# A change to a kernel

A Trainium2 kernel in Tile. Each change is traced through the code before it is run; then its result is given, and at the end why.

## The inputs

From the reference program:

~~~python
kernel_name = 'mk_flamingo_gated_d4_seqx_r4_766c80'
~~~

The reference program's inputs, by name, type and shape:

~~~text
x: float32 [4, 512, 512]
ctx_1024: float32 [4, 512, 256]
fside_BxSx2_0: float32 [4, 512, 2]
g_xattn: float32 [4]
g_ffn: float32 [4]
L0_xattn_Wq: float32 [512, 512]
L0_xattn_bq: float32 [512]
L0_xattn_Wk: float32 [256, 512]
L0_xattn_bk: float32 [512]
L0_xattn_Wv: float32 [256, 512]
L0_xattn_bv: float32 [512]
L0_xattn_Wkv_dca: float32 [256, 1024]
L0_xattn_bkv_dca: float32 [1024]
L0_xattn_qn_w: float32 [32]
L0_xattn_qn_b: float32 [32]
L0_xattn_kn_w: float32 [32]
L0_xattn_kn_b: float32 [32]
L0_xattn_kn_dca_w: float32 [32]
L0_xattn_kn_dca_b: float32 [32]
L0_xattn_Wo: float32 [512, 512]
L0_xattn_bo: float32 [512]
L0_ffn_up_weight: float32 [2048, 512]
L0_ffn_down_weight: float32 [512, 2048]
L0_ffn_up_scale: float32 [2048]
L0_ffn_down_scale: float32 [512]
L0_ffn_output_scale: float32 [1]
L1_xattn_Wq: float32 [128, 256]
L1_xattn_bq: float32 [128]
L1_xattn_Wk: float32 [128, 256]
L1_xattn_bk: float32 [128]
L1_ffn_weight: int8 [512, 512]
L1_ffn_w_scale: float32 [512, 1]
L1_ffn_bias: float32 [512]
L2_xattn_in_proj_w: float32 [512, 256]
L2_xattn_conv_w: float32 [512, 4]
L2_xattn_conv_b: float32 [512]
L2_xattn_x_proj_w: float32 [48, 512]
L2_xattn_dt_proj_w: float32 [512, 16]
L2_xattn_dt_proj_b: float32 [512]
L2_xattn_A_log: float32 [512, 16]
L2_xattn_D: float32 [512]
L2_ffn_gate_w: float32 [8, 512]
L2_ffn_w_gate: float32 [8, 512, 352]
L2_ffn_w_up: float32 [8, 512, 352]
L2_ffn_w_down: float32 [8, 352, 512]
L3_xattn_Wq: float32 [512, 512]
L3_xattn_Wkv: float32 [256, 1024]
L3_xattn_Wout: float32 [512, 512]
L3_xattn_bout: float32 [512]
L3_ffn_Wsh_up: float32 [2, 512, 256]
L3_ffn_Wsh_down: float32 [2, 256, 512]
L3_ffn_Wrt_up: float32 [16, 512, 256]
L3_ffn_Wrt_down: float32 [16, 256, 512]
L3_ffn_W_router: float32 [512, 16]
~~~

## The kernel

This version passes the check below. Parts that the changes do not touch are left out, as marked.

~~~python
import math
from contextlib import ExitStack, contextmanager
import concourse.bass as bass
import concourse.tile as tile
from concourse import mybir
from concourse.masks import make_identity
from concourse._compat import with_exitstack
F32 = mybir.dt.float32
BF16 = mybir.dt.bfloat16
F16 = mybir.dt.float16
I8 = mybir.dt.int8
I32 = mybir.dt.int32
# ... lines 13 to 16 left out
P = 128
NB = 4
S = 512
D = 512
DC = D // P
TB = S // P
NT = NB * TB
# ... lines 24 to 30 left out
            self.end()
        self.waiting.append((f, args))
    def end(self):
        for f, args in self.waiting:
            f(*args)
        self.waiting = []
class Net:
# ... lines 38 to 44 stand in the diff
            tc.tile_pool(name="rows", bufs=1, space=bass.MemoryType.DRAM)
        )
        self.gx = self.const.tile([P, 4], F32, name="gx")
        self.gf = self.const.tile([P, 4], F32, name="gf")
        nc.sync.dma_start(self.gx, a["g_xattn"].partition_broadcast(P))
        nc.sync.dma_start(self.gf, a["g_ffn"].partition_broadcast(P))
        self.x = []
        for b in range(NB):
            for t in range(b * TB, (b + 1) * TB):
                xt = self.const.tile([P, D], F32, name=f"x_{t}")
# ... lines 55 to 60 left out
        nc.gpsimd.affine_select(
            out=self.tri, in_=self.tri, pattern=[[1, P]], compare_op=ALU.is_gt, fill=0.0,
# ... lines 63 to 66 left out
        self.sorted = {}
        for name, blocks in (("s5", NT * 2 + 8), ("s7", NT * 2 + 16)):
            rows = [self.dp.tile([blocks * P, D], F32, name=f"{name}_{k}") for k in ("xs", "ys")]
            self.sorted[name] = (blocks, *rows)
# ... lines 71 to 78 left out
        nc.scalar.activation(self.gf, self.gf, AF.Tanh)
    @contextmanager
    def pools(self, **bufs):
        with ExitStack() as stack:
            for name, n in bufs.items():
                space = {"space": bass.MemoryType.PSUM} if name[0:2] == "ps" else {}
                p = self.tc.tile_pool(name=name, bufs=n, reuse_waits="tile", **space)
                setattr(self, name, stack.enter_context(p))
# ... lines 87 to 105 stand in the diff
            t, self.a["ctxT"][:, b * S : (b + 1) * S].rearrange("(c p) n -> p c n", p=P)
        )
        return t
    def w(self, name):
        return self.wp.tile([P, 2048], F32, tag="w", name=name)
    def u(self, name):
        return self.up.tile([P, 2048], F32, tag="u", name=name)
    def t(self, name):
        return self.tp.tile([P, 512], F32, tag="t", name=name)
# ... lines 115 to 129 left out
    def lnstats(self, name, tiles, key=""):
# ... lines 131 to 134 left out
        for i, x in enumerate(tiles):
# ... lines 136 to 139 left out
        nc.scalar.activation(rs, mv[:, :, 1], AF.Sqrt, bias=self.eps[1e-5])
        nc.vector.reciprocal(rs, rs)
        return mv, rs
    def ln(self, name, tiles, out=None):
# ... lines 144 to 146 left out
        for i, x in enumerate(tiles):
            xl = out[:, i, :] if out is not None else self.t(f"xl_{name}_{i}")
# ... lines 149 to 153 left out
    def lnT(self, name, b, out=None, room=None):
        nc = self.nc
        xl = self.ln(name, self.x[b * TB : (b + 1) * TB], out=out)
        xT = (room or self.u)(f"xT_{name}").rearrange("p (c n) -> p c n", c=DC)
        for c in range(DC):
# ... lines 159 to 162 left out
                )
            self.evict(c, xT[:, c, :], pt)
        return xT
    def transposed(self, name, src, dst, i=0):
        pt = self.mm(f"ptr_{name}")
        for c in range(4):
            self.nc.tensor.transpose(
# ... lines 170 to 204 stand in the diff
        LEAD = 12
        cxs = {0: self.context("s0", 0)}
        wkv = self.w("s0_wkv").rearrange("p (c n) -> p c n", c=CC)
        wq = self.w("s0_wq").rearrange("p (c n) -> p c n", c=DC)
        wd = self.u("s0_wd").rearrange("p (c n) -> p c n", c=CC)
        wo = self.w("s0_wo").rearrange("p (c n) -> p c n", c=DC)
        nc.sync.dma_start(wkv, a["s0_wkv"].rearrange("(c p) n -> p c n", p=P))
# ... lines 212 to 218 left out
        bo = self.bcast("s0_bo", a["s0_bo"])
        fixed = lambda name, shape, dtype=F32: self.gp.tile(shape, dtype, tag=name, name=name)
        bvs = fixed("s0_bvs", [P, 2, 4])
        for i, k in enumerate(("s0_bkv", "s0_bd")):
# ... lines 223 to 226 left out
        for i, k in enumerate(("qn_w", "qn_b", "kn_w", "kn_b", "kn_dca_w", "kn_dca_b")):
            nc.sync.dma_start(nw32[:, i : i + 1], a[k].rearrange("(p o) -> p o", o=1))
        rep = fixed("s0_rep", [HD, 4, HD])
        nc.vector.tensor_copy(
            rep, self.ident[0:HD, 0:HD].unsqueeze(1).to_broadcast([HD, 4, HD])
# ... lines 232 to 244 left out
        def centre(name, v):
# ... lines 246 to 251 left out
            nc.vector.tensor_tensor(v, v, st.unsqueeze(len(shape) - 1).to_broadcast(shape), op=ALU.add)
# ... lines 253 to 261 left out
        def normed(name, v, va, rows=P):
            nc.scalar.activation(va, va, AF.Sqrt, scale=1.0 / HD, bias=self.eps[1e-6][0:rows])
            nc.vector.reciprocal(va, va)
            nc.vector.tensor_tensor(
                v, v, va.unsqueeze(2).to_broadcast([rows, va.shape[1], HD]), op=ALU.mult
            )
        stats, made = {}, {}
        def pieces(b):
# ... lines 270 to 272 left out
            xs = self.x[b * TB : (b + 1) * TB]
            kT, qT = (self.kq.tile([P, 4, S], F32, tag=k, name=f"s0_{k}_{b}") for k in ("kT", "qT"))
            v4 = self.vp.tile([P, TB, D], F32, tag="v", name=f"s0_v_{b}")
# ... lines 276 to 281 left out
            def kv(k):
# ... lines 283 to 285 left out
                for i in range(2):
                    self.chain(
# ... lines 288 to 299 left out
            def turned(k, y, dst, wi):
# ... lines 301 to 305 left out
                for i in range(2):
                    lo = (2 * y + i) * P
                    nc.scalar.activation(
                        dst[:, :, lo : lo + P], pt[:, i], AF.Identity,
                        scale=nw[:, wi : wi + 1], bias=nw[:, wi + 1 : wi + 2],
                    )
            def xT(y):
                if y == 0:
                    mv, rs = stats[b]
                    room["xl"] = []
                    for i, x in enumerate(xs):
# ... lines 317 to 321 left out
                    room["xT"] = self.u(f"s0_xT_{b}").rearrange("p (c n) -> p c n", c=DC)
# ... lines 323 to 331 left out
            def query(y):
# ... lines 333 to 335 left out
                for i in range(2):
                    t = 2 * y + i
                    self.chain(
                        pq[:, i, :],
                        [(room["xT"][:, c, t * P : (t + 1) * P], wq[:, c, :]) for c in range(DC)],
                    )
                nc.vector.tensor_tensor(
                    room["q"][:, y * 1024 : (y + 1) * 1024].rearrange("p (i n) -> p i n", i=2),
                    pq,
                    bq.unsqueeze(1).to_broadcast([P, 2, 512]),
# ... lines 346 to 355 left out
            def short():
# ... lines 357 to 369 left out
                wide = lambda r: r.unsqueeze(2).to_broadcast([P, TB * H, ND])
# ... lines 371 to 395 left out
        def second():
# ... lines 397 to 406 left out
            self.chain(
# ... lines 408 to 432 left out
            for c in range(CC):
                nc.vector.tensor_copy(
                    cr[:, c], cd[:, c].unsqueeze(2).to_broadcast([P, NB, 8, ND])
# ... lines 436 to 438 left out
            for step, base, cm in ((-ND, 0, 1), (ND, ND - 1, -1)):
                nc.gpsimd.affine_select(
                    out=mask, in_=mask, pattern=[[0, 2], [step, 8], [0, HD]],
                    compare_op=ALU.is_ge, fill=0.0, base=base, channel_multiplier=cm,
                )
            vbd = fixed("s0_vbd", [P, NB, D])
            for b in range(NB):
                pv = self.sc(f"s0_pvd_{b}")[:, 0, :]
                self.chain(
                    pv,
# ... lines 449 to 453 left out
                nc.vector.tensor_tensor(vbd[:, b, :], pv, mask, op=ALU.mult)
            made["kbd"], made["vbd"] = kbd, vbd
        maxT = {}
        def maxima():
# ... lines 458 to 475 left out
            for b in range(NB):
                kT, qT = made[b][0:2]
                for g in range(4):
                    nmx = self.s(f"s0_nmx_{b}_{g}", 16, "s0_nmx")
                    for t in range(TB):
                        for y in range(2):
# ... lines 482 to 485 left out
                            parts = []
                            for i in range(2):
                                rows = slice(32 * (2 * y + i), 32 * (2 * y + i + 1))
                                parts.append((
# ... lines 490 to 494 left out
                            def after(ps=ps, nmx=nmx, at=4 * t + 2 * y):
# ... lines 496 to 500 left out
                                freed.append(i.ins)
                            yield parts, freed[-2:-1], after
# ... lines 503 to 506 left out
        def weigh(b, g, k, prs):
# ... lines 508 to 513 left out
            def part(out, lhs):
                parts = []
                for j in range(4):
                    h = slice((4 * g + j) * HD, (4 * g + j + 1) * HD)
                    parts.append((
                        out[HD * j : HD * (j + 1), :], lhs(h), prs[j // 2][0:n, j % 2, :], flags
                    ))
                self.together(parts)
# ... lines 522 to 533 left out
        def summed(b, g, r):
            pd = self.sc(f"s0_pd_{b}_{g}")[:, 0, :]
            nc.tensor.matmul(
                pd, lhsT=made["vbd"][:, b, g * P : (g + 1) * P], rhs=made[b][3][:, g // 2, :],
# ... lines 538 to 540 left out
            nc.vector.scalar_tensor_tensor(
                oTs[b, g], pd, bv[:, g : g + 1], r, op0=ALU.add, op1=ALU.add
# ... lines 543 to 546 left out
        def project(b, y):
            po = self.sc(f"s0_po_{b}_{y}")
            for i in range(2):
                ts = slice((2 * y + i) * P, (2 * y + i + 1) * P)
                self.chain(po[:, i, :], [(oTs[b, g][:, ts], wo[:, g, :]) for g in range(4)])
            for i in range(2):
                t = 2 * y + i
                r = self.t(f"s0_r_{b}_{t}")
                nc.vector.tensor_tensor(r, po[:, i, :], bo, op=ALU.add)
                self.residual(b * TB + t, r, self.gx[:, 0:1])
        def flush(what):
            last, what.waiting = what.waiting, []
            for f, args in last:
# ... lines 560 to 566 left out
        for _ in range(LEAD):
            parts, freed, after = next(beside)
            self.together(parts, freed)
            after()
        for b in range(NB):
# ... lines 572 to 575 left out
            for g in range(4):
                for k in range(TB):
                    n = min(P, M - k * P)
                    prs = [None, None]
                    for i in (1, 0):
                        pl = self.ps4.tile([P, 2, S], F32, tag="pl", name=f"pl_s0_{b}_{g}_{k}_{i}")
                        parts, less = [], []
                        for j in (2 * i, 2 * i + 1):
                            rows = slice(32 * j, 32 * (j + 1))
                            out = pl[0:n, j % 2, :]
                            parts.append((
# ... lines 587 to 593 left out
                        more, freed, after = next(beside, None) or ([], [], None)
                        self.together(parts + more, freed)
                        self.together(less)
# ... lines 597 to 599 left out
                        nc.scalar.activation(prs[i][0:n], pl[0:n], AF.Exp)
                        if after:
                            after()
                        flush((later, behind)[i])
                        if i == 1:
                            behind(weigh, b, g, k, prs, more=True)
                        slot += 1
                        while todo and (count - len(todo)) * room < slot * count:
                            todo.pop(0)()
            assert not todo
        while behind.waiting:
            flush(behind)
            flush(later)
    def residual(self, t, r, gate):
# ... lines 614 to 620 stand in the diff
        for c in range(DC):
            t = self.w(f"s1_wu_{c}")
            nc.sync.dma_start(t, a["s1_upT"][c * P : (c + 1) * P, :])
            nc.scalar.activation(t, t, AF.Sign)
            wu.append(t)
        wd = []
        for c in range(4):
# ... lines 628 to 632 left out
            nc.scalar.activation(t, t, AF.Sign)
            wd.append(v)
        us = self.s("s1_us", FC)
        nc.sync.dma_start(us, a["s1_us"].rearrange("(f p) -> p f", p=P))
        ds = self.bcast("s1_ds", a["s1_ds"])
        osc = self.s("s1_os", 1)
        nc.sync.dma_start(osc, a["s1_os"].partition_broadcast(P))
# ... lines 640 to 645 stand in the diff
            if f2 == 0:
                accs[i] = [self.mm(f"s1_acc_{i}_{t}") for t in range(HT)]
# ... lines 648 to 667 stand in the diff
                if i % 2 and f2 == 0 and b + 1 < NB:
                    xTs[b + 1] = self.lnT(f"s1_{b + 1}", b + 1)
# ... lines 670 to 678 stand in the diff
                    f = 2 * f2 + j
                    nc.scalar.activation(
# ... lines 681 to 687 stand in the diff
        wqk = self.w("s2_w")[:, 0 : CC * 256].rearrange("p (c n) -> p c n", c=CC)
        nc.sync.dma_start(wqk, a["s2_w"].rearrange("(c p) n -> p c n", p=P))
        bqk = self.s("s2_b", 2)
        nc.sync.dma_start(bqk, a["s2_b"].rearrange("(k p) -> p k", p=P))
        for b in range(NB):
            qk = []
            cx = self.context("s2", b)
            for i in range(2):
                pq = self.mm(f"s2_pq_{b}_{i}")
                self.chain(
# ... lines 698 to 707 left out
            for m in range(TB):
# ... lines 709 to 716 left out
                nc.scalar.activation(at, pe, AF.Exp, bias=nmx, accum_out=sm)
# ... lines 718 to 721 left out
            aside(2)
            for t in range(TB):
                po = self.mm(f"s2_po_{b}_{t}")
                self.chain(
                    po, [(xT[:, k, t * P : (t + 1) * P], aT[:, k, :]) for k in range(TB)]
                )
                self.residual(b * TB + t, po, self.gx[:, 1:2])
    def s3(self, aside):
        nc, a = self.nc, self.a
        MAGIC = 1.5 * 2.0**23
        w8 = self.wp.tile([P, DC, 128], I32, tag="w", name="s3_w8")
        nc.sync.dma_start(w8, a["s3_wT"].rearrange("(c p) n -> p c n", p=P))
        w = self.wp.tile([P, DC, 512], BF16, tag="w", name="s3_w")
        nc.vector.tensor_copy(w, w8.bitcast(I8))
        wsc = self.bcast("s3_wsc", a["s3_wsc"])
        bias = self.bcast("s3_bias", a["s3_bias"])
        for b in range(NB):
            xl = self.ln(f"s3_{b}", self.x[b * TB : (b + 1) * TB])
            aside(1)
# ... lines 741 to 748 left out
            for t in range(TB):
# ... lines 750 to 757 left out
                for c in range(DC):
# ... lines 759 to 763 left out
                self.chain(po, [(qT[:, c * P : (c + 1) * P], w[:, c, :]) for c in range(DC)])
# ... lines 765 to 769 left out
                nc.vector.tensor_tensor(h, r, bias, op=ALU.add)
                self.residual(b * TB + t, h, self.gf[:, 1:2])
    def states(self):
        nc, a = self.nc, self.a
        N, EC = 16, DC
# ... lines 775 to 777 left out
        wx = fixed("s4_wx", [P, EC, 3 * N])
        for i in range(3):
            nc.sync.dma_start(
                wx[:, :, i * N : (i + 1) * N],
                a["s4_xT"].rearrange("(c p) n -> p c n", p=P)[:, :, 32 * i : 32 * i + N],
            )
        wdt = fixed("s4_wdt", [N, 512])
        nc.sync.dma_start(wdt, a["s4_dtT"])
        cw = fixed("s4_cw", [P, EC, 4])
        nc.sync.dma_start(cw, a["s4_cw"].rearrange("(c p) k -> p c k", p=P))
        vec = fixed("s4_vec", [P, 3, EC])
        for i, k in enumerate(("s4_cb", "s4_dtb", "s4_D")):
            nc.sync.dma_start(vec[:, i, :], a[k].rearrange("(c p) -> p c", p=P))
        am = fixed("s4_A", [P, EC, N])
# ... lines 792 to 794 left out
        names = (("dl", 512), ("du", 512), ("u", 512), ("bc", 2 * N), ("y", 512))
        rows = [
            {k: self.dp.tile([n, S], F32, name=f"s4_{k}_{b}") for k, n in names} for b in range(NB)
        ]
        self.out4 = [r["y"] for r in rows]
        pre = lambda name: self.psb.tile([P, S], F32, tag="pre", name=f"s4_{name}")
        def pieces(b):
            part = lambda k, e: rows[b][k][e * P : (e + 1) * P, :]
            room = {}
            def channels(e):
                if e == 0:
                    room["cx"] = self.context("s4", b)
                    room["u"] = self.up.tile([P, EC, S], F32, tag="u4", name=f"s4_u_{b}", bufs=1)
                pi = pre(f"pi_{b}_{e}")
# ... lines 809 to 814 stand in the diff
                nc.scalar.copy(xp[:, 3 : S + 3], pi)
                xc = self.t(f"s4_xc_{b}_{e}")
                nc.vector.tensor_scalar(xc, xp[:, 0:S], cw[:, e, 0:1], None, op0=ALU.mult)
                for k in range(1, 4):
                    nc.vector.scalar_tensor_tensor(
                        xc, xp[:, k : S + k], cw[:, e, k : k + 1], xc, op0=ALU.mult, op1=ALU.add
                    )
                u = room["u"][:, e, :]
                nc.scalar.activation(u, xc, AF.Silu, bias=vec[:, 0, e : e + 1])
# ... lines 824 to 844 stand in the diff
                    nc.vector.scalar_tensor_tensor(z, z1, -1.0, z, op0=ALU.add, op1=ALU.subtract)
                for z1 in z1s:
                    nc.scalar.activation(z1, z1, AF.Ln)
                for e, v, z, z1 in zip(es, vs, zs, z1s):
                    nc.vector.tensor_tensor(z1, z1, z, op=ALU.subtract)
                    nc.vector.tensor_tensor(v, v, z1, op=ALU.add)
                    nc.sync.dma_start(part("dl", e), v)
                    nc.vector.tensor_tensor(z1, v, room["u"][:, e, :], op=ALU.mult)
                    nc.sync.dma_start(part("du", e), z1)
# ... lines 854 to 860 stand in the diff
                self.qp.tile([P, S], F32, tag=k, name=f"s4_{k}_{b}_{e}_{n}", bufs=bufs)
                for k, bufs in (("B", 4), ("C", 5), ("da", 2), ("h", 7))
            )
            db = self.psb.tile([P, S], F32, tag="db", name=f"s4_db_{b}_{e}_{n}")
            for t, i in ((br, n), (cr, N + n)):
                nc.sync.dma_start(t, rows[b]["bc"][i, :].partition_broadcast(P))
            nc.vector.tensor_tensor(db, br, du, op=ALU.mult)
# ... lines 868 to 871 left out
        def summed(n, hs, y):
            parts = []
            for i, h in enumerate(hs):
                for r in range(2):
                    at = r if i == 0 else 1 - r
                    k = slice(64 * r, 64 * (r + 1))
                    parts.append((
# ... lines 879 to 888 stand in the diff
                got = {}
                for k in ("dl", "du", "u"):
                    got[k] = self.qp.tile(
                        [P, S], F32, tag=f"r{k}", name=f"s4_r{k}_{b}_{e}", bufs=1 + (k != "u")
                    )
                    nc.sync.dma_start(got[k], rows[b][k][e * P : (e + 1) * P, :])
                y = self.psb.tile([P, 2, S], F32, tag="y", name=f"s4_y_{b}_{e}")
                waiting = []
                for n in range(0, N, 2):
# ... lines 898 to 901 left out
                    if todo and n % 6 == 2:
                        todo.pop(0)()
                    yield
# ... lines 905 to 908 left out
                nc.vector.scalar_tensor_tensor(
                    u, u, vec[:, 2, e : e + 1], y[:, 0, :], op0=ALU.mult, op1=ALU.add
# ... lines 911 to 913 left out
    def s4(self):
        nc = self.nc
        EC = DC
        for b in range(NB):
            y = self.w(f"s4_y4_{b}").rearrange("p (c n) -> p c n", c=EC)
            nc.sync.dma_start(y, self.out4[b].rearrange("(c p) n -> p c n", p=P))
            g4 = self.w(f"s4_g_{b}")
            g = g4.rearrange("p (c n) -> p c n", c=EC)
            self.ln(f"s4_{b}", self.x[b * TB : (b + 1) * TB], out=g)
            nc.scalar.activation(g4, g4, AF.Silu)
            for e in range(EC):
                nc.vector.tensor_tensor(g[:, e, :], g[:, e, :], y[:, e, :], op=ALU.mult)
            for t in range(TB):
                pt = self.mm(f"s4_pt_{b}_{t}")
                for e in range(EC):
# ... lines 929 to 931 left out
                self.residual(b * TB + t, pt, self.gx[:, 2:3])
    def top2(self, name, xl, wr, E, keep=None):
        nc = self.nc
        pr = self.mm(f"{name}_pr")
        for b in range(NB):
            xT = self.lnT(f"{name}_{b}", b, out=xl[b])
            if keep is not None:
                keep.append(xT)
            for t in range(b * TB, (b + 1) * TB):
                self.chain(
                    pr[:, t * E : (t + 1) * E],
                    [
                        (xT[:, c, (t % TB) * P : (t % TB + 1) * P], wr[:, c, :])
                        for c in range(DC)
# ... lines 946 to 948 left out
        wide = lambda v: v.unsqueeze(2).to_broadcast([P, NT, E])
# ... lines 950 to 952 left out
        down = down.unsqueeze(1).to_broadcast([P, NT, E])
        big = lambda k: self.sp.tile([P, NT * E], F32, tag=f"top_{k}", name=f"{name}_{k}", bufs=1)
        row = lambda k: self.sp.tile([P, NT], F32, tag=f"row_{k}", name=f"{name}_{k}", bufs=1)
        p, q = three(big("p")), three(big("q"))
        m = row("m")
# ... lines 958 to 964 left out
        for i in range(2):
            top = row(f"top{i}")
# ... lines 967 to 982 left out
    def places(self, name, hots, E):
        nc = self.nc
        blocks = self.sorted[name][0]
# ... lines 986 to 988 left out
        room = self.u(f"{name}_room")
        hot, keep, cnt, upto = (room[:, 256 * k : 256 * k + NT * E] for k in range(4))
        nc.vector.tensor_tensor(t3(hot), hots[0], hots[1], op=ALU.add)
        before = self.mm(f"{name}_before")[:, 0 : NT * E]
        inside = self.mm(f"{name}_inside")[:, 0 : NT * E]
        nc.tensor.matmul(before, lhsT=self.tri, rhs=hot, start=True, stop=True)
# ... lines 995 to 1012 left out
        js = tmp("js", blocks)
        nc.gpsimd.iota(
            js, pattern=[[1, blocks]], base=0, channel_multiplier=0,
            allow_small_or_imprecise_dtypes=True,
        )
        le = room[:, 1024 : 1024 + blocks * E].rearrange("p (j e) -> p j e", e=E)
        nc.vector.tensor_tensor(
            le,
            end.unsqueeze(1).to_broadcast([P, blocks, E]),
            js.unsqueeze(2).to_broadcast([P, blocks, E]),
            op=ALU.is_le,
        )
        of = tmp("of", blocks)
        nc.vector.tensor_reduce(of, le, axis=AX.X, op=ALU.add)
        ofi = self.sp.tile([P, blocks], I32, tag="pl_ofi", name=f"{name}_ofi", bufs=1)
        nc.vector.tensor_scalar(ofi, of, float(E - 1), None, op0=ALU.min)
        nc.vector.tensor_tensor(nb, end, nb, op=ALU.subtract)
        nc.vector.tensor_scalar(nb, nb, float(P), None, op0=ALU.mult)
        nc.vector.tensor_tensor(upto, upto, cnt, op=ALU.subtract)
        nc.vector.tensor_tensor(
            u3, u3, nb.unsqueeze(2).to_broadcast([P, E, NT]), op=ALU.add
# ... lines 1034 to 1046 left out
    def scatter(self, name, rows, places):
        nc, tc = self.nc, self.tc
        xs = self.sorted[name][1]
        done = []
        for t in range(NT):
            for ati in places:
                i = nc.gpsimd.indirect_dma_start(
                    out=xs,
# ... lines 1055 to 1058 left out
                for other in done:
                    tc.declare_no_dep(i.ins, other.ins, reason="no two scatters write the same row")
                done.append(i)
    def block(self, name, j):
        if j % 4 == 0:
            self.rows = self.u(f"{name}_xb_{j}").rearrange("p (k n) -> p k n", k=4)
            self.nc.gpsimd.dma_start(
                self.rows,
                self.sorted[name][1][j * P : (j + 4) * P, :].rearrange("(k p) n -> p k n", p=P),
            )
        xT = self.t(f"{name}_xbT_{j}").rearrange("p (c n) -> p c n", c=DC)
# ... lines 1070 to 1073 left out
    def put(self, name, j, po):
# ... lines 1075 to 1077 left out
        if j % 4 == 3:
            self.nc.gpsimd.dma_start(
                self.sorted[name][2][(j - 3) * P : (j + 1) * P, :].rearrange(
# ... lines 1081 to 1084 left out
    def gather(self, name, places, weights):
        nc = self.nc
        for t in range(NT):
            for i, (ati, w) in enumerate(zip(places, weights)):
                y = self.t(f"{name}_g_{t}_{i}")
                nc.gpsimd.indirect_dma_start(
                    out=y,
                    out_offset=None,
                    in_=self.sorted[name][2],
                    in_offset=bass.IndirectOffsetOnAxis(ap=ati[:, t : t + 1].bitcast(U32), axis=0),
                )
                self.residual(t, y, w[:, t : t + 1])
    def s5(self):
        nc, a = self.nc, self.a
        E, I = 8, 352
        parts = [(0, P), (P, P), (2 * P, I - 2 * P)]
        wr = self.const.tile([P, DC, E], F32, name="s5_wr")
# ... lines 1102 to 1108 left out
        wt = self.gated("s5", hots, tops, m, self.gf[:, 2:3])
        places, ofi = self.places("s5", hots, E)
        self.scatter("s5", [xl[t // TB][:, t % TB, :] for t in range(NT)], places)
        for j in range(self.sorted["s5"][0]):
            e = self.expert(ofi, j, E)
            one = bass.ds(e, 1)
            wg = self.w(f"s5_wg_{j}")[:, 0 : DC * I].rearrange("p (c n) -> p c n", c=DC)
            nc.sync.dma_start(wg, a["s5_wg"][one].rearrange("e (c p) n -> p (e c) n", p=P))
            wu = self.w(f"s5_wu_{j}")[:, 0 : DC * I].rearrange("p (c n) -> p c n", c=DC)
            nc.sync.dma_start(wu, a["s5_wu"][one].rearrange("e (c p) n -> p (e c) n", p=P))
# ... lines 1119 to 1127 left out
            for i, ww in enumerate((wg, wu)):
                for k, (lo, n) in enumerate(parts):
                    self.chain(
                        pg[0:n, i, k * P : (k + 1) * P],
                        [(ww[:, c, lo : lo + n], xT[:, c, :]) for c in range(DC)],
                    )
            g = self.t(f"g_s5_{j}")
            last = parts[2][1]
            for rows, cols in ((P, slice(0, 2 * P)), (last, slice(2 * P, 3 * P))):
                nc.scalar.activation(g[0:rows, cols], pg[0:rows, 0, cols], AF.Silu)
                nc.vector.tensor_tensor(
                    g[0:rows, cols], g[0:rows, cols], pg[0:rows, 1, cols], op=ALU.mult
                )
            po = self.mm(f"s5_po_{j}")
            self.chain(
                po, [(g[0:n, k * P : (k + 1) * P], wd[0:n, k, :]) for k, (_, n) in enumerate(parts)]
# ... lines 1144 to 1146 left out
    def s6(self):
        nc, a = self.nc, self.a
        H, HD = 32, 16
        wq = self.w("s6_wq").rearrange("p (c n) -> p c n", c=DC)
        wkv = self.w("s6_wkv").rearrange("p (c n) -> p c n", c=CC)
        wo = self.w("s6_wo").rearrange("p (c n) -> p c n", c=DC)
# ... lines 1153 to 1155 left out
        bo = self.bcast("s6_bo", a["s6_bo"])
# ... lines 1157 to 1165 left out
        for name, shift in (("cos", 0.25), ("sin", 0.0)):
            an = self.const.tile([P, NT * 8], F32, name=f"s6_{name}")
            v = an.rearrange("p (t k f) -> p t k f", k=2, f=4)
            for k in range(2):
                nc.vector.tensor_tensor(
                    v[:, :, k, :],
                    pos[:, :, k : k + 1].to_broadcast([P, NT, 4]),
                    fr.unsqueeze(1).to_broadcast([P, NT, 4]),
# ... lines 1174 to 1187 left out
        def rope(name, ps, t, fill):
            out = self.rp.tile([P, H, 32], F32, tag="r", name=f"rope_{name}")
            nc.gpsimd.memset(out[:, :, 16:32], 0.0)
            if fill:
                nc.gpsimd.memset(out[:, :, 16:17], fill)
            x = ps.rearrange("p (m h k) -> p m h k", m=2, h=H)
            cos, sin = (v[:, t, :].unsqueeze(1).to_broadcast([P, H, 8]) for v in trig)
# ... lines 1195 to 1223 left out
        def pieces(b):
# ... lines 1225 to 1231 left out
            xs = self.x[b * TB : (b + 1) * TB]
            room = {}
            cols = lambda k: slice(k * P, (k + 1) * P)
            def key(k):
                pkv = self.sc(f"s6_pkv_{b}_{k}")
                for i in range(2):
                    half = slice(512 * i, 512 * (i + 1))
                    self.chain(
                        pkv[:, i, :], [(cx[:, c, cols(k)], wkv[:, c, half]) for c in range(CC)]
# ... lines 1241 to 1245 left out
            def keyT(k):
                headsT(
                    f"s6k_{b}_{k}", room.pop(("k", k)),
                    lambda y, pt: nc.scalar.mul(kT[y][:, :, cols(k)], pt, HD**-0.5),
                )
            def xT(y):
                if y == 0:
                    mv, rs = stats[b]
                    room["xl"] = []
                    for i, x in enumerate(xs):
# ... lines 1256 to 1260 left out
                    room["xT"] = self.up.tile([P, DC, S], F32, tag="xT", name=f"s6_xT_{b}")
                pt = self.sc(f"s6_ptx_{b}_{y}")
                for i in range(2):
                    for t in range(TB):
                        nc.tensor.transpose(
                            pt[:, i, cols(t)], room["xl"][t][:, cols(2 * y + i)], self.ident
                        )
                nc.scalar.copy(room["xT"][:, 2 * y : 2 * y + 2, :], pt)
            def query(t):
                pq = self.mm(f"s6_pq_{b}_{t}")
                self.chain(pq, [(room["xT"][:, c, cols(t)], wq[:, c, :]) for c in range(DC)])
                room["q", t] = rope(f"q_{b}_{t}", pq, b * TB + t, None)
            def queryT(t):
                headsT(
                    f"s6q_{b}_{t}", room.pop(("q", t)),
                    lambda y, pt: nc.scalar.copy(qT[y][:, :, cols(t)], pt),
# ... lines 1277 to 1288 left out
        def maxima():
# ... lines 1290 to 1301 left out
            for b in range(NB):
                kT, qT = made[b][0:2]
                for g in range(8):
                    for t in range(TB):
                        for y in range(2):
# ... lines 1307 to 1310 left out
                            parts = []
                            for i in range(2):
                                rows = slice(32 * (2 * y + i), 32 * (2 * y + i + 1))
                                parts.append((
# ... lines 1315 to 1319 left out
                            def after(ps=ps, dst=top[g % 2][:, t, 2 * y : 2 * y + 2, 16:17]):
# ... lines 1321 to 1324 left out
                                freed.append(i.ins)
                            yield parts, freed[-2:-1], after
# ... lines 1327 to 1330 left out
        def flush(what):
            last, what.waiting = what.waiting, []
            for f, args in last:
                f(*args)
        def weigh(b, g, k, prs):
# ... lines 1336 to 1338 left out
            parts = []
            for j in range(4):
                h = 4 * g + j
                parts.append((
# ... lines 1343 to 1347 left out
            self.together(parts)
# ... lines 1349 to 1352 left out
        def norm(b, g, oT):
            if g == 0:
                o4s[b] = self.up.tile([P, TB, D], F32, tag="o", name=f"s6_o_{b}")
# ... lines 1356 to 1363 left out
            nc.vector.tensor_tensor(
                o4s[b][:, :, 64 * g : 64 * (g + 1)].rearrange("p t (h d) -> p t h d", d=HD),
                v[:, :, :, 0:16],
                ri.to_broadcast([P, TB, 4, HD]),
# ... lines 1368 to 1371 left out
        def project(b, t):
            oT = self.t(f"s6_oTT_{b}_{t}").rearrange("p (c n) -> p c n", c=DC)
# ... lines 1374 to 1377 left out
        def projected(b, t, oT):
            po = self.mm(f"s6_po_{b}_{t}")
            self.chain(po, [(oT[:, c, :], wo[:, c, :]) for c in range(DC)])
            rr = self.t(f"s6_rr_{b}_{t}")
            nc.vector.tensor_tensor(rr, po, bo, op=ALU.add)
            self.residual(b * TB + t, rr, self.gx[:, 3:4])
# ... lines 1384 to 1388 left out
        for _ in range(LEAD):
            parts, freed, after = next(beside)
            self.together(parts, freed)
            after()
        for b in range(NB):
# ... lines 1394 to 1397 left out
            for g in range(8):
                y, gi = g // 4, g % 4
                for k in range(TB):
                    prs = [None, None]
                    for i in (1, 0):
                        pl = self.ps4.tile([P, 2, S], F32, tag="pl", name=f"pl_s6_{b}_{g}_{k}_{i}")
                        parts = []
                        for j in (2 * i, 2 * i + 1):
                            rows = slice(32 * j, 32 * (j + 1))
                            parts.append((
# ... lines 1408 to 1412 left out
                        more, freed, after = next(beside, None) or ([], [], None)
                        self.together(parts + more, freed)
# ... lines 1415 to 1418 left out
                        if after:
                            after()
# ... lines 1421 to 1426 left out
                        while i == 0 and todo and (count - len(todo)) * room < slot * count:
                            todo.pop(0)()
# ... lines 1429 to 1432 left out
    def s7(self):
        nc, a = self.nc, self.a
        ESH, ERT, I = 2, 16, 256
        wr = self.const.tile([P, DC, ERT], F32, name="s7_wr")
# ... lines 1437 to 1440 left out
        wt = self.gated("s7", hots, tops, m, self.gf[:, 3:4])
        places, ofi = self.places("s7", hots, ERT)
        self.scatter("s7", [xl[t // TB][:, t % TB, :] for t in range(NT)], places)
        def weights(name, up, dn):
            w = self.w(f"s7_w_{name}")
            wu = w[:, 0:1024].rearrange("p (c n) -> p c n", c=DC)
            wd = w[:, 1024:2048].rearrange("p (c n) -> p c n", c=2)
            nc.sync.dma_start(wu, up.rearrange("e (c p) n -> p (e c) n", p=P))
            nc.sync.dma_start(wd, dn.rearrange("e (c p) n -> p (e c) n", p=P))
            return wu, wd
        for e in range(ESH):
            wu, wd = weights(f"sh{e}", a["s7_su"][e : e + 1], a["s7_sd"][e : e + 1])
            for b in range(NB):
                ph = self.sc(f"s7_ph_{e}_{b}")
                for i in range(2):
                    self.chain(
                        ph[:, i, :],
                        [(wu[:, c, i * P : (i + 1) * P], xT[b][:, c, :]) for c in range(DC)],
                    )
                hT = []
                for i in range(2):
                    h = self.t(f"s7_h_{e}_{b}_{i}")
                    nc.scalar.activation(h, ph[:, i, :], AF.Gelu)
                    hT.append(h)
                for t in range(TB):
                    po = self.mm(f"s7_po_{e}_{b}_{t}")
                    self.chain(
                        po, [(hT[i][:, t * P : (t + 1) * P], wd[:, i, :]) for i in range(2)]
                    )
                    self.residual(b * TB + t, po, self.gf[:, 3:4])
        for j in range(self.sorted["s7"][0]):
            one = bass.ds(self.expert(ofi, j, ERT), 1)
            wu, wd = weights(f"rt{j}", a["s7_ru"][one], a["s7_rd"][one])
            xb = self.block("s7", j)
            ph = self.mm(f"s7_ph_{j}")
            for i in range(2):
                self.chain(
                    ph[:, i * P : (i + 1) * P],
                    [(wu[:, c, i * P : (i + 1) * P], xb[:, c, :]) for c in range(DC)],
                )
            h = self.t(f"s7_hb_{j}")[:, 0 : 2 * P]
            nc.scalar.activation(h, ph[:, 0 : 2 * P], AF.Gelu)
            po = self.mm(f"s7_pb_{j}")
            self.chain(po, [(h[:, i * P : (i + 1) * P], wd[:, i, :]) for i in range(2)])
# ... lines 1485 to 1487 left out
def kernel_body(ctx: ExitStack, tc: tile.TileContext, a: dict, out: bass.AP):
    net = Net(ctx, tc, a)
    with net.pools(
        gp=1, cp=1, wp=3, kq=2, vp=2, up=3, bp=3, tp=6, sp=2, ps4=1, ps2=2, ps1=1
    ):
        net.s0()
    with net.pools(cp=2, wp=8, up=2, bp=3, tp=8, sp=2, gp=1, qp=3, ps1=4, psb=1):
        states = net.states()
        def aside(n):
# ... lines 1497 to 1503 stand in the diff
            pass
        net.s4()
    with net.general():
        net.s5()
    with net.pools(cp=1, wp=3, kq=4, vp=2, up=1, rp=2, tp=6, bp=1, sp=2, ps4=1, ps2=2, ps1=1):
        net.s6()
    with net.general():
        net.s7()
    for t in range(NT):
        tc.nc.sync.dma_start(out[t * P : (t + 1) * P, :], net.x[t])
def lay_out(i):
# ... lines 1515 to 1518 left out
    pairs = lambda v: np.moveaxis(v.reshape(-1, 32, 8, 2), 3, 1).reshape(-1, 512)
    xp = np.zeros((512, 80), np.float32)
    for k in range(3):
        xp[:, 32 * k : 32 * k + 16] = i["L2_xattn_x_proj_w"].T[:, 16 * k : 16 * k + 16]
    a = {
# ... lines 1524 to 1558 left out
        "s6_wq": pairs(i["L3_xattn_Wq"]),
        "s6_wkv": np.concatenate([pairs(i["L3_xattn_Wkv"][:, :512]), i["L3_xattn_Wkv"][:, 512:]], 1),
# ... lines 1561 to 1571 left out
def kernel(**inputs):
# ... lines 1573 to 1582 left out
    out = nc.dram_tensor("out_x", (NB * S, D), F32, kind="ExternalOutput").ap()
# ... lines 1584 to 1586 left out
    return np.asarray(r.results[0]["out_x"]).reshape(NB, S, D)
~~~

## The check

Each version is built for the chip and then run in the instruction-level simulator with its race detector on. The run must end, and the outputs must be finite and agree with the reference within bounds. A version can fail by a data race, a semaphore race, a deadlock, NaN or inf, wrong values, a read of memory that it has not written, or a refusal by the build. The simulator fills memory that was never written with NaN and refuses most reads of bytes that still belong to an earlier tile. Tile gives a tile its slot at its first write; tiles of one tag take their slots in the order in which the code first writes them, while other ready work may be reordered; a deadlock over slots is found when the kernel is built.

## Change 1, to the kernel above

~~~diff
--- before.py
+++ after.py
@@ -38,7 +38,6 @@
     def __init__(self, ctx, tc, a):
         self.nc, self.tc, self.a = tc.nc, tc, a
         self.last = None
-        self.main = None
         nc = self.nc
         self.const = ctx.enter_context(tc.tile_pool(name="const", bufs=1))
         self.dp = ctx.enter_context(
@@ -87,19 +86,6 @@
             yield
     def general(self):
         return self.pools(cp=2, wp=8, up=7, bp=6, tp=7, sp=2, ps2=2, ps1=4)
-    def zeros(self, after):
-        zero = self.t("zero")
-        i = self.nc.gpsimd.memset(zero, 0.0)
-        self.tc.add_manual_dep(
-            i.ins, after.ins.name,
-            mybir.DependencyInfo(mybir.DependencyClass.Sync, mybir.DependencyReason.DATA),
-            reason="zeros after the first loads",
-        )
-        for blocks, xs, _ in self.sorted.values():
-            self.nc.gpsimd.dma_start(
-                xs.rearrange("(j p) n -> p j n", p=P),
-                zero.unsqueeze(1).to_broadcast([P, blocks, D]),
-            )
     def context(self, name, b):
         t = self.cp.tile([P, CC, S], F32, tag="ctx", name=f"ctx_{name}_{b}")
         self.nc.sync.dma_start(
@@ -170,35 +156,35 @@
                 pt[:, c * P : (c + 1) * P], src[:, c * P : (c + 1) * P], self.ident
             )
         self.evict(i, dst, pt.rearrange("p (c n) -> p c n", c=4))
-    def chain(self, out, pairs):
+    def chain(self, out, pairs, tied=False):
         for i, (l, r) in enumerate(pairs):
             ins = self.nc.tensor.matmul(
                 out, lhsT=l, rhs=r, start=(i == 0), stop=(i == len(pairs) - 1)
             ).ins
-        return ins
-    def together(self, products, after=(), order=()):
+            if tied:
+                self.tie(ins)
+    def tie(self, ins):
+        if self.last is not None:
+            self.tc.add_manual_dep(
+                ins, self.last.name,
+                mybir.DependencyInfo(mybir.DependencyClass.NoSync, mybir.DependencyReason.DATA),
+                reason="order of products",
+            )
+        self.last = ins
+    def together(self, products, after=()):
         tc = self.tc
         for i, (out, l, r, flags) in enumerate(products):
             with ExitStack() as stack:
                 if i:
                     stack.enter_context(tc.high_priority())
                 ins = self.nc.tensor.matmul(out, lhsT=l, rhs=r, **flags).ins
-            info = lambda c: mybir.DependencyInfo(c, mybir.DependencyReason.DATA)
-            if self.last is not None:
+            self.tie(ins)
+            for other in after if i == 0 else ():
                 tc.add_manual_dep(
-                    ins, self.last.name, info(mybir.DependencyClass.NoSync),
-                    reason="order of products",
-                )
-            if i == 0:
-                for other in order:
-                    tc.add_manual_dep(
-                        ins, other.name, info(mybir.DependencyClass.NoSync), reason="not sooner"
-                    )
-                for other in after:
-                    tc.add_manual_dep(
-                        ins, other.name, info(mybir.DependencyClass.Sync), reason="start together"
-                    )
-            self.last = ins
+                    ins, other.name,
+                    mybir.DependencyInfo(mybir.DependencyClass.Sync, mybir.DependencyReason.DATA),
+                    reason="start together",
+                )
     def s0(self):
         nc, a = self.nc, self.a
         H, HD, M, ND = 16, 32, 496, 16
@@ -614,7 +600,7 @@
         return self.nc.vector.scalar_tensor_tensor(
             self.x[t], r, gate, self.x[t], op0=ALU.mult, op1=ALU.add
         )
-    def s1(self, aside):
+    def s1(self, states, aside):
         nc, a = self.nc, self.a
         FC = 2048 // P
         wu = []
@@ -640,6 +626,7 @@
         nc.vector.tensor_scalar(ds, ds, osc, None, op0=ALU.mult)
         behind = Behind()
         xTs = {0: self.lnT("s1_0", 0)}
+        next(states)
         accs = {}
         HT = TB // 2
         def down(i, f2, hT):
@@ -648,20 +635,19 @@
             for j in range(2):
                 f = 2 * f2 + j
                 for t in range(HT):
-                    nc.tensor.matmul(
+                    ins = nc.tensor.matmul(
                         accs[i][t],
                         lhsT=hT[:, j, t * P : (t + 1) * P],
                         rhs=wd[f // 4][:, f % 4, :],
                         start=(f == 0),
                         stop=(f == FC - 1),
-                    )
+                    ).ins
+                    self.tie(ins)
             if f2 == FC // 2 - 1:
                 for t in range(HT):
                     r = self.t(f"s1_r_{i}_{t}")
                     nc.vector.tensor_tensor(r, accs[i][t], ds, op=ALU.mult)
-                    last = self.residual(i * HT + t, r, self.gf[:, 0:1])
-                if i == 1:
-                    self.zeros(last)
+                    self.residual(i * HT + t, r, self.gf[:, 0:1])
         for i in range(2 * NB):
             b, cols = i // 2, slice(i % 2 * HT * P, (i % 2 + 1) * HT * P)
             for f2 in range(FC // 2):
@@ -670,9 +656,11 @@
                 ph = self.mm(f"s1_ph_{i}_{f2}").rearrange("p (j n) -> p j n", j=2)
                 for j in range(2):
                     fs = slice((2 * f2 + j) * P, (2 * f2 + j + 1) * P)
-                    self.main = self.chain(
-                        ph[:, j, :], [(wu[c][:, fs], xTs[b][:, c, cols]) for c in range(DC)]
+                    self.chain(
+                        ph[:, j, :], [(wu[c][:, fs], xTs[b][:, c, cols]) for c in range(DC)],
+                        tied=True,
                     )
+                aside(1)
                 behind.end()
                 hT = self.t(f"s1_hT_{i}_{f2}").rearrange("p (j n) -> p j n", j=2)
                 for j in range(2):
@@ -681,7 +669,7 @@
                         hT[:, j, :], ph[:, j, :], AF.Relu, scale=us[:, f : f + 1]
                     )
                 behind(down, i, f2, hT, more=True)
-                aside(2)
+                aside(1)
         behind.end()
     def s2(self, aside):
         nc, a = self.nc, self.a
@@ -809,6 +797,7 @@
                 self.chain(
                     pi,
                     [(wi[:, c, e * P : (e + 1) * P], room["cx"][:, c, :]) for c in range(CC)],
+                    tied=True,
                 )
                 xp = self.tp.tile([P, S + 3], F32, tag="t", name=f"s4_xp_{b}_{e}")
                 nc.gpsimd.memset(xp[:, 0:3], 0.0)
@@ -824,21 +813,21 @@
                 nc.sync.dma_start(part("u", e), u)
             def low():
                 pd = pre(f"pd_{b}")[0 : 3 * N]
-                self.chain(pd, [(wx[:, e, :], room["u"][:, e, :]) for e in range(EC)])
+                self.chain(pd, [(wx[:, e, :], room["u"][:, e, :]) for e in range(EC)], tied=True)
                 room["low"] = self.t(f"s4_low_{b}")
                 nc.scalar.copy(room["low"][0 : 3 * N], pd)
                 nc.sync.dma_start(rows[b]["bc"], room["low"][N : 3 * N])
+            def raw(e):
+                pv = pre(f"pv_{b}_{e}")
+                self.chain(pv, [(wdt[:, e * P : (e + 1) * P], room["low"][0:N])], tied=True)
+                bias = vec[:, 1, e : e + 1]
+                room["v", e], room["z", e] = (self.t(f"s4_{k}_{b}_{e}") for k in ("v", "z"))
+                nc.scalar.activation(room["z", e], pv, AF.Abs, bias=bias)
+                nc.scalar.activation(room["v", e], pv, AF.Relu, bias=bias)
             def delta(es):
-                vs, zs, z1s = ([self.t(f"s4_{k}_{b}_{e}") for e in es] for k in ("v", "z", "z1"))
-                for i, e in enumerate(es):
-                    pv = pre(f"pv_{b}_{e}")
-                    nc.tensor.matmul(
-                        pv, lhsT=wdt[:, e * P : (e + 1) * P], rhs=room["low"][0:N],
-                        start=True, stop=True,
-                    )
-                    bias = vec[:, 1, e : e + 1]
-                    nc.scalar.activation(zs[i], pv, AF.Abs, bias=bias)
-                    nc.scalar.activation(vs[i], pv, AF.Relu, bias=bias)
+                raw(es[1])
+                vs, zs = ([room.pop((k, e)) for e in es] for k in ("v", "z"))
+                z1s = [self.t(f"s4_z1_{b}_{e}") for e in es]
                 for z, z1 in zip(zs, z1s):
                     nc.scalar.activation(z, z, AF.Exp, scale=-1.0)
                     nc.vector.tensor_scalar(z1, z, 1.0, None, op0=ALU.add)
@@ -854,7 +843,7 @@
             return (
                 [lambda e=e: channels(e) for e in range(EC)]
                 + [low]
-                + [lambda: delta((0, 1)), lambda: delta((2, 3))]
+                + [lambda: raw(0), lambda: delta((0, 1)), lambda: raw(2), lambda: delta((2, 3))]
             )
         def state(b, e, n, dl, du):
             br, cr, da, h = (
@@ -879,10 +868,11 @@
                         y[64 * at : 64 * (at + 1), i, :], self.ident[k, k], h[k, :],
                         dict(start=(n == 0), stop=(n == N - 2)),
                     ))
-            self.together(parts, order=[self.main] if self.main else [])
+            self.together(parts)
+        yield
         for piece in pieces(0):
             piece()
-            yield
+        yield
         for b in range(NB):
             todo = pieces(b + 1) if b + 1 < NB else []
             for e in range(EC):
@@ -1497,7 +1487,8 @@
             with tc.high_priority(offset=-4000):
                 for _ in range(n):
                     next(states, None)
-        net.s1(aside)
+        next(states)
+        net.s1(states, aside)
         net.s2(aside)
         net.s3(aside)
         for _ in states:
~~~

### Trace

**Step 1. The diff, hunk by hunk.**
- `__init__` loses `self.main`.
- The method `zeros` is deleted. It took a `t` tile, memset it, and issued DMAs over all rows of each DRAM tile `xs` of `s5` and `s7`.
- `chain` gains `tied` and returns nothing. The new `tie` adds a NoSync edge from the previous tied product. `together` loses `order`.
- `s1` takes `states`, calls `next(states)` after the first `lnT`, ties the `down` products and the `ph` chains, and splits `aside(2)` into two `aside(1)`. The call `self.zeros(last)` goes.
- In `states` three chains become tied. `delta` is split into `raw` and `delta`, so `v` and `z` tiles of tag `t` live across pieces. The yields around `pieces(0)` change.
- The caller adds `next(states)` before `net.s1(states, aside)`.

**Step 2. Names and signatures.** `self.main` was read only in `self.together(parts, order=[self.main] if self.main else [])`, which is replaced. The printed calls of `chain` are bare statements. Every printed `together` call passes at most products and `freed`. `tie` reads `self.last`, which `self.last = None` sets first. The new matmul in `down` takes `.ins`, as `chain` does. The names close on the printed lines.

**Step 3. Does the generator still yield the right number of times?** The first `next(states)` runs the setup and stops at the bare `yield`. The second, in `s1`, runs all nine pieces of batch 0: four `channels`, `low`, `raw(0)`, `delta((0, 1))`, `raw(2)`, `delta((2, 3))`. The loop then yields once per `n` in `range(0, 16, 2)`: 8 per `e`, 32 per batch, 128 in all. `s1` has 8 × 8 trips with two `aside(1)`, which is 128 calls. Batches 0 to 2 pop a piece at `n % 6 == 2`, that is n = 2, 8 and 14, so 12 pops stand against 9 pieces. At `e` = 0 the pops are channels 0, 1, 2; at `e` = 1 channel 3, `low`, `raw(0)`; at `e` = 2 the remaining three. Each piece runs once, in order. `raw(0)` fills `room["v", 0]` and `room["z", 0]`; `raw(es[1])` fills the keys for 1; `room.pop((k, e))` then finds both.

**Step 4. Can the `t` slots run out?** The pool has `tp=8`. Inside `delta((0, 1))` the live tiles are `low`, two `v`, two `z` and two `z1`, which is 7. At either `aside(1)` one `hT` waits for its `down`: before `behind.end()` it is the previous one, after `behind(down, ...)` the new one. That makes 8. The old `delta` also held 7 of its own.

The new long-lived pair is `v` and `z` after `raw(0)` or `raw(2)`. At the worst place, `self.lnT(f"s1_{b + 1}", b + 1)`, the count is `low`, `v`, `z`, four `xl` and one pending `hT`, again 8. In `s3` four `xl` are live across `aside(1)`, but Step 3 exhausts the pieces within `s1`. On the printed lines the count fits. Any further `t` tile in the left-out part of `ln` cannot be seen.

**Step 5. Can the ties close a cycle?** Every edge runs from an earlier traced product to a later one. `down(i, f2)` is traced after the `ph` chain of the next trip, and its `hT` depends on the earlier `ph`. The `pre` tag has one slot, and each `raw` traces its two activations right after its chain, so the next `pre` writer finds its release earlier in code. `accs[i]` takes two `mm` tiles of four. At a change of `i`, the old pair is read out in the same `behind.end()` that precedes the new pair's first `down`. No tied product needs something that only a later tied product gives.

NoSync orders issue only. The data dependencies stay tracked; the deleted Sync edge served only `zeros`, and the `after` edges are still Sync. The PSUM pools are unchanged: `psb=1` gives `pre`, `db` and a two-bank `y`, beside `ps1=4`. That is eight banks, the count the Trainium skill gives on its PSUM page.

**Step 6. With `zeros` gone, who writes `xs`?** The tiles come from `self.dp.tile([blocks * P, D], F32, ...)`, with blocks `NT * 2 + 8` = 40 for `s5` and `NT * 2 + 16` = 48 for `s7`. That is 5120 and 6144 rows. The only other printed writer is `scatter`: for each of 16 `t` and each of the two `places`, one indirect DMA with `out=xs` and 128 indices. It writes at most 16 × 2 × 128 = 4096 rows, and "no two scatters write the same row".

So 5120 − 4096 = 1024 rows of `s5`, and 2048 of `s7`, keep what they held before. Expert groups start at multiples of P (`nb` is multiplied by `float(P)`), so these rows are the padding at group ends and the spare blocks.

**Step 7. Are those rows read?** `s5` runs `for j in range(self.sorted["s5"][0])`, j = 0 to 39. `block` loads at j = 0, 4, ..., 36 with `self.sorted[name][1][j * P : (j + 4) * P, :]`. The first load covers rows 0 to 511, the one at j = 20 rows 2560 to 3071, the last rows 4608 to 5119. Ten loads of 512 rows cover all 5120 rows with no condition on occupancy. At least 1024 of them were never written, whatever the routing. `s7` does the same over 48 blocks.

**Step 8. Could the unwritten rows be harmless?** `gather` takes only places that were scattered, so padding results may never reach `out`. But the check fails a version for the read itself, and the bytes read are NaN. If the run went on, they would then go through the transposes and products of `block` and `s5`. The deleted `xs.rearrange("(j p) n -> p j n", p=P)` DMAs were the only printed writes to the padding. The initialisation lines 71 to 78 are left out; nothing printed there writes `xs`.

**Step 9. Weighing.** The reordering, the yields and the slots close on the printed lines. The lost zero fill is certain on every schedule and is met at the `s5` block loads: 1024 rows of a DRAM tile are read unwritten. NaN on the way is the same fault seen one step later. The forecast is a failure by a read of memory never written.

Verdict before the run: it reads memory that it has not written, or goes out of bounds (chance of passing: 8 in 100).

### Result

The version produced NaN or inf.

~~~text
NonfiniteError: s5_xs_106 has 60416 nan elements, 23.046875%
~~~

## Trying a fix

Steps 6 and 7 found this. In the message, 60416 NaN elements at 23.046875% make a region of 262144, one four-block load of s5_xs_106; 60416 / 512 is 118 unwritten rows. The repair restores the zero fill for s5 and s7 at its proven place in s1.

~~~diff
--- before.py
+++ after.py
@@ -87,4 +87,17 @@
     def general(self):
         return self.pools(cp=2, wp=8, up=7, bp=6, tp=7, sp=2, ps2=2, ps1=4)
+    def zeros(self, after):
+        zero = self.t("zero")
+        i = self.nc.gpsimd.memset(zero, 0.0)
+        self.tc.add_manual_dep(
+            i.ins, after.ins.name,
+            mybir.DependencyInfo(mybir.DependencyClass.Sync, mybir.DependencyReason.DATA),
+            reason="zeros after the first loads",
+        )
+        for blocks, xs, _ in self.sorted.values():
+            self.nc.gpsimd.dma_start(
+                xs.rearrange("(j p) n -> p j n", p=P),
+                zero.unsqueeze(1).to_broadcast([P, blocks, D]),
+            )
     def context(self, name, b):
         t = self.cp.tile([P, CC, S], F32, tag="ctx", name=f"ctx_{name}_{b}")
@@ -648,5 +661,7 @@
                     r = self.t(f"s1_r_{i}_{t}")
                     nc.vector.tensor_tensor(r, accs[i][t], ds, op=ALU.mult)
-                    self.residual(i * HT + t, r, self.gf[:, 0:1])
+                    last = self.residual(i * HT + t, r, self.gf[:, 0:1])
+                if i == 1:
+                    self.zeros(last)
         for i in range(2 * NB):
             b, cols = i // 2, slice(i % 2 * HT * P, (i % 2 + 1) * HT * P)
~~~

The fills write all 5120 rows of s5 and 6144 of s7 before the scatters, so every block load reads written rows. The new load is one short-lived t tile beside a pool of eight; the fills need only the memset, which waits for an earlier residual, so no slot cycle appears. The ties, the split delta and the new yields stay. A fault in s5 or later, hidden until now, is the remaining risk. Chance of passing: 90 in 100.

The patched version passed the check.

The pass confirms that the missing fill was the fault; the patched version was not run on a chip. The patch cures it: every row of both `xs` tiles is written before its block loads. It takes back the change's removal of `zeros` and keeps the rest. The zero tile is not "beside a pool of eight": `self.t` takes one of the `tp=8` slots. Another place for the fill would be `scatter`, before its loop (not run).

## Why change 1 failed

The deciding rule comes from the check: float32 DRAM memory that was never written is NaN, and a DMA that reads it fails whether or not the result is used. Before the change, `zeros` gave the padding rows finite contents ahead of `scatter`. The value need be finite but not zero, because `gather` reads only scattered places. What a chip would hold in those rows is not settled by the code shown, nor whether a NaN there could spread through the left-out lines of `block` (not run).

The trace in hindsight. Steps 6 and 7 decided it, and their counts of unwritten and loaded rows recount. The cause in step 9 is right, but the verdict before the run named another kind of failure: the run reported NaN. Step 9 is also false in putting the NaN "one step later": the message names `s5_xs`, the DRAM tile that the block load reads, so the NaN was met at the unwritten read itself. The counts of step 3 (128 yields, 12 pops for 9 pieces) and of step 5 (8 banks) recount. The patched version passed with the ties, yields and split `delta` in place, so the slots of step 4 and the ties of step 5 held, even with one more `t` tile in `s1`. Step 4 rested partly on the left-out lines of `ln`; step 8 on those of `block` and on lines 71 to 78.

To carry over. When a change removes an initial fill of a buffer that is later scattered into, compare the rows the scatters write with the rows that any later access reads, padding included.
